# A change to a kernel

A Trainium2 kernel in Tile for eight cores. Each change is traced through the code before it is run; then its result is given, and at the end why.

## The inputs

From the reference program:

~~~python
kernel_name = 'mk_flamingo_gated_d2_seqx_r4_c59b8e'
~~~

The reference program's inputs, by name, type and shape, before any split over the cores:

~~~text
x: bfloat16 [8, 256, 256]
ctx_1024: bfloat16 [8, 77, 256]
g_xattn: bfloat16 [2]
g_ffn: bfloat16 [2]
L0_ffn_W_r: bfloat16 [256, 256]
L0_ffn_W_k: bfloat16 [256, 256]
L0_ffn_W_v: bfloat16 [256, 256]
L0_ffn_mu_r: bfloat16 [256]
L0_ffn_mu_k: bfloat16 [256]
L1_xattn_w_q: bfloat16 [256, 256]
L1_xattn_b_q: bfloat16 [256]
L1_xattn_w_kv: bfloat16 [256, 512]
L1_xattn_b_kv: bfloat16 [512]
L1_xattn_w_out: bfloat16 [256, 256]
L1_xattn_b_out: bfloat16 [256]
L1_ffn_Wg: bfloat16 [8, 256]
L1_ffn_W1: bfloat16 [8, 1024, 256]
L1_ffn_b1: bfloat16 [8, 1024]
L1_ffn_Wo: bfloat16 [256, 512]
L1_ffn_bo: bfloat16 [256]
~~~

## The kernel

This version passes the check below.

~~~python
from contextlib import ExitStack
from concourse import mybir
from concourse.kernels.custom_comms.operand import get_peer_info
from concourse.libnrt import PhysicalAddress, logical_to_physical_core_id
BF = mybir.dt.bfloat16
F32 = mybir.dt.float32
ALU = mybir.AluOpType
ACT = mybir.ActivationFunctionType
AX = mybir.AxisListType
ET = mybir.EngineType
AB = (4, 6)
PAD = -3e38
KCH = 116
CH_HEADS = ((0, 2), (1, 3), (3, 2), (4, 2))
def input_shard_spec():
    s = ("core_a", "core_b", "hbm")
    return {"x": (s, None, None), "ctx_1024": (s, None, None)}
def kernel(tc, ins, outs):
    nc = tc.nc
    out = outs[0]
    V, S, P, T = nc.vector, nc.scalar, nc.gpsimd, nc.tensor
    with ExitStack() as es:
        cp = es.enter_context(tc.sbuf_pool(name="const", bufs=1))
        wp = es.enter_context(tc.sbuf_pool(name="work", bufs=2))
        pp = es.enter_context(tc.psum_pool(name="ps", bufs=1))
        def big(shape, b, dt=F32, name="big"):
            return pp.tile(shape, dt, name=f"{name}{b}", tag=f"big{b}", bufs=3)
        tp = [pp.tile([128, 8, 128], BF, name=f"tp{b}", tag=f"tp{b}", bufs=1) for b in range(2)]
        tpf = [t[:].rearrange("p a b -> p (a b)").bitcast(F32).rearrange("p (a b) -> p a b", b=128) for t in tp]
        def tpp(n, b):
            return tp[b][:, 0:n, :]
        def keep_warm(cols, n, b):
            for _ in range(n):
                T.matmul(tpf[b][:, 0 : cols // 128], ident[:],
                         ident[:].unsqueeze(1).to_broadcast([128, cols // 128, 128]), start=True, stop=True)
        man = ExitStack()
        man.enter_context(tc.manual_schedule(engines={ET.Pool, ET.DVE, ET.Activation, ET.PE}))
        x = cp.tile([128, 2, 256], BF, name="x")
        ctxn = cp.tile([77, 256], BF, name="ctxn")
        g4 = cp.tile([128, 4], BF, name="g4")
        vecs = cp.tile([128, 128], BF, name="vecs")
        vmu = cp.tile([6, 128], BF, name="vmu")
        rows = cp.tile([1, 512], BF, name="rows")
        wq = cp.tile([128, 2, 3, 128], BF, name="wq")
        bqr = cp.tile([3, 128], BF, name="bqr")
        wkv = cp.tile([128, 2, 512], BF, name="wkv")
        wout = cp.tile([128, 2, 256], BF, name="wout")
        bo8 = cp.tile([8, 256], BF, name="bo8")
        WrT = cp.tile([128, 2, 256], BF, name="WrT")
        WkT = cp.tile([128, 2, 256], BF, name="WkT")
        WvT = cp.tile([128, 2, 256], BF, name="WvT")
        WoT = cp.tile([128, 4, 256], BF, name="WoT")
        W1T = [cp.tile([128, 2, 1024], BF, name=f"W1T{e}") for e in range(8)]
        every = [cp.tile([128, 7, 256], BF, name=f"every{b}") for b in range(2)]
        yo = [cp.tile([128, 256], BF, name=f"yo{b}") for b in range(2)]
        ident = cp.tile([128, 128], BF, name="ident")
        mask = cp.tile([128, 6], BF, name="mask")
        maskv = cp.tile([128, 4, 6], BF, name="maskv")
        dum = cp.tile([1, 1], F32, name="dum")
        mhalf = cp.tile([128, 1], F32, name="mhalf")
        ones = cp.tile([1, 128], BF, name="ones")
        sel3 = cp.tile([3, 3, 128], BF, name="sel3")
        xn2T = cp.tile([128, 2, 257], BF, name="xn2T")
        sts = [cp.tile([128, 9], F32, name=f"sts{b}") for b in range(2)]
        qa = [cp.tile([128, 3, 128], BF, name=f"qa{b}") for b in range(2)]
        mpad = [cp.tile([128, 3, 128], BF, name=f"mpad{b}") for b in range(2)]
        Kblk = cp.tile([128, 3, 4 * KCH], BF, name="Kblk")
        Vblk = cp.tile([KCH, 12, 3, 17], BF, name="Vblk")
        Lpad = cp.tile([128, 2, 14], F32, name="Lpad")
        V.memset(dum[:], 0.0)
        V.memset(ident[:], 1.0)
        V.memset(mask[:], 0.25)
        V.memset(maskv[:], 1.0)
        for b in range(2):
            V.memset(sts[b][:, 6:8], 0.0)
            V.memset(sts[b][:, 8:9], 256 * 1e-5)
        V.memset(mhalf[:], -0.5)
        V.memset(ones[:], 1.0)
        V.memset(xn2T[:, :, 0:1], 0.0)
        V.memset(wq[:, :, 2, 64:96], 0.0)
        V.memset(wq[:, :, :, 96:128], 0.0)
        V.memset(bqr[:], 0.0)
        xin = ins["x"][0].rearrange("(b p) d -> p b d", p=128)
        nc.sync.dma_start(out=x[:, 0, :], in_=xin[:, 0, :])
        S.dma_start(out=ctxn[:], in_=ins["ctx_1024"][0])
        nc.sync.dma_start(out=x[:, 1, :], in_=xin[:, 1, :])
        S.dma_start(out=vmu[0:2, :], in_=ins["L0_ffn_mu_r"][:].rearrange("(a b) -> a b", b=128))
        S.dma_start(out=vmu[2:4, :], in_=ins["L0_ffn_mu_k"][:].rearrange("(a b) -> a b", b=128))
        S.activation(dum[:], dum[:], ACT.Gelu)
        S.dma_start(out=wkv[:], in_=ins["L1_xattn_w_kv"][:, :].rearrange("(c p) n -> p c n", p=128))
        nc.sync.dma_start(out=vmu[4:6, :], in_=ins["L1_xattn_b_kv"][256:512].rearrange("(a b) -> a b", b=128))
        nc.sync.dma_start_transpose(out=WkT[:], in_=ins["L0_ffn_W_k"][:, :])
        nc.sync.dma_start_transpose(out=WrT[:], in_=ins["L0_ffn_W_r"][:, :])
        nc.sync.dma_start(out=rows[:, 0:256], in_=ins["L1_xattn_b_kv"][0:256].unsqueeze(0))
        nc.sync.dma_start_transpose(out=WvT[:], in_=ins["L0_ffn_W_v"][:, :])
        nc.sync.dma_start(out=wout[:], in_=ins["L1_xattn_w_out"][:, :].rearrange("(c p) n -> p c n", p=128))
        nc.sync.dma_start(out=rows[:, 256:512], in_=ins["L1_xattn_b_out"][:].unsqueeze(0))
        wqi = ins["L1_xattn_w_q"][:, :].rearrange("(c p) n -> p c n", p=128)
        for c in range(2):
            nc.sync.dma_start(out=wq[:, c, 0:2, 0:96], in_=wqi[:, c, 0:192].rearrange("p (j d) -> p j d", j=2))
        nc.sync.dma_start(out=wq[:, :, 2, 0:64], in_=wqi[:, :, 192:256])
        nc.sync.dma_start(out=bqr[0:2, 0:96], in_=ins["L1_xattn_b_q"][0:192].rearrange("(j d) -> j d", j=2))
        nc.sync.dma_start(out=bqr[2:3, 0:64], in_=ins["L1_xattn_b_q"][192:256].unsqueeze(0))
        for e in range(8):
            nc.sync.dma_start_transpose(out=W1T[e][:], in_=ins["L1_ffn_W1"][e])
        nc.sync.dma_start_transpose(out=WoT[:], in_=ins["L1_ffn_Wo"][:, :])
        P.affine_select(out=ident[:], in_=ident[:], pattern=[[-1, 128]], compare_op=ALU.is_equal,
                        fill=0.0, base=0, channel_multiplier=1)
        P.dma_start(out=g4[:, 0:2], in_=ins["g_xattn"][:].partition_broadcast(128))
        P.dma_start(out=g4[:, 2:4], in_=ins["g_ffn"][:].partition_broadcast(128))
        P.affine_select(out=mask[:], in_=mask[:], pattern=[[-16, 6]], compare_op=ALU.is_ge,
                        fill=0.0, base=0, channel_multiplier=1)
        P.affine_select(out=mask[:], in_=mask[:], pattern=[[16, 6]], compare_op=ALU.is_ge,
                        fill=0.0, base=15, channel_multiplier=-1)
        tg = cp.tile([128, 4], F32, name="tg")
        hgf0 = cp.tile([128, 1], F32, name="hgf0")
        tgx0, tgx1, tgf1 = tg[:, 0:1], tg[:, 1:2], tg[:, 3:4]
        ctxT = cp.tile([128, 2, 77], BF, name="ctxT")
        ctxR = cp.tile([128, 2, 4 * KCH], BF, name="ctxR")
        vT = cp.tile([128, 68], F32, name="vT")
        bvT = cp.tile([128, 2], BF, name="bvT")
        WgT = cp.tile([128, 16], BF, name="WgT")
        omu = cp.tile([128, 4], F32, name="omu")
        Wr1 = cp.tile([128, 2, 256], BF, name="Wr1")
        Wr2 = cp.tile([128, 2, 256], BF, name="Wr2")
        Wk1 = cp.tile([128, 2, 256], BF, name="Wk1")
        Wk2 = cp.tile([128, 2, 256], BF, name="Wk2")
        crow = cp.tile([1, 256], BF, name="crow")
        x1 = [cp.tile([128, 256], F32, name=f"x1_{b}") for b in range(2)]
        x2 = [cp.tile([128, 256], F32, name=f"x2_{b}") for b in range(2)]
        x3 = [cp.tile([128, 256], F32, name=f"x3_{b}") for b in range(2)]
        xn4T = cp.tile([128, 2, 256], BF, name="xn4T")
        comb = cp.tile([128, 2, 8], BF, name="comb")
        m8 = cp.tile([128, 2, 8], F32, name="m8")
        sn = cp.tile([128, 2, 8], F32, name="sn")
        def prep_ctx():
            pt = tp[1][:, 0:2, :]
            for c in range(2):
                T.transpose(pt[:, c, 0:77], ctxn[:, 128 * c : 128 * c + 128], ident[0:77, 0:77])
            return lambda: V.tensor_copy(ctxT[:], pt[:, :, 0:77])
        def prep_mu():
            pt = tp[0][:, 0, :]
            T.transpose(pt[:, 0:6], vmu[:], ident[0:6, 0:6])
            V.tensor_copy(vT[:, 0:4], pt[:, 0:4])
            V.tensor_copy(bvT[:], pt[:, 4:6])
            V.tensor_scalar(omu[:], vT[:, 0:4], -1.0, 1.0, ALU.mult, ALU.add)
        def prep_wk():
            for c in range(2):
                S.activation(Wk2[:, c], WkT[:, c], ACT.Copy, scale=omu[:, 2 + c : 3 + c])
            S.activation(Wk1[:, 1], WkT[:, 1], ACT.Copy, scale=vT[:, 3:4])
        def prep_wr():
            for c in range(2):
                V.tensor_scalar(Wr1[:, c], WrT[:, c], vT[:, c : c + 1], None, ALU.mult)
                V.tensor_scalar(Wr2[:, c], WrT[:, c], omu[:, c : c + 1], None, ALU.mult)
        def prep_tanh():
            S.activation(tg[:], g4[:], ACT.Tanh)
        def prep_sel():
            P.tensor_copy(Kblk[96:102, 0:2, 0:462].rearrange("p j (h k) -> p j h k", k=77),
                          ident[96:102, 96:102].unsqueeze(1).unsqueeze(3).to_broadcast([6, 2, 6, 77]))
            P.tensor_copy(Kblk[96:102, 2, 0:308].rearrange("p (h k) -> p h k", k=77),
                          ident[96:102, 96:100].unsqueeze(2).to_broadcast([6, 4, 77]))
            P.affine_select(out=maskv[:], in_=maskv[:], pattern=[[KCH, 4], [-77, 6]], compare_op=ALU.is_ge,
                            fill=0.0, base=0, channel_multiplier=1)
            P.affine_select(out=maskv[:], in_=maskv[:], pattern=[[-KCH, 4], [77, 6]], compare_op=ALU.is_ge,
                            fill=0.0, base=76, channel_multiplier=-1)
        def late_dmas():
            P.dma_start(out=vecs[0:64, :], in_=ins["L1_ffn_b1"][:, :].rearrange("e (a b) -> (e a) b", b=128))
            P.dma_start(out=vecs[64:80, :], in_=ins["L1_ffn_Wg"][:, :].rearrange("e (a b) -> (e a) b", b=128))
            P.dma_start(out=bo8[:], in_=ins["L1_ffn_bo"][:].partition_broadcast(8))
        def prep_vecs():
            pt = tp[0][:, 0, :]
            T.transpose(pt[:, 0:80], vecs[0:80, :], ident[0:80, 0:80])
        def prep_vecs_copy():
            pt = tp[0][:, 0, :]
            V.tensor_copy(vT[:, 4:68], pt[:, 0:64])
            V.tensor_copy(WgT[:], pt[:, 64:80])
        def prep_pads():
            V.memset(Kblk[:, 0:2, 462:464], 0.0)
            V.memset(Kblk[:, 2, 308:464], 0.0)
            V.memset(Kblk[64:96, 2, 0:308], 0.0)
            V.memset(Lpad[:, :, 8:14], PAD)
        def prep_ctxr():
            V.memset(ctxR[:, :, 462:464], 0.0)
            V.tensor_copy(ctxR[:, :, 0:462].rearrange("p c (h k) -> p c h k", k=77),
                          ctxT[:].unsqueeze(2).to_broadcast([128, 2, 6, 77]))
        kps = []
        def prep_k():
            for j in range(3):
                n = 96 if j < 2 else 64
                kp = big([96, 77], 1)
                for c in range(2):
                    T.matmul(kp[0:n], wkv[:, c, 96 * j : 96 * j + n], ctxT[:, c, :], start=(c == 0), stop=False)
                T.matmul(kp[0:n], rows[:, 96 * j : 96 * j + n], ones[:, 0:77], start=False, stop=True)
                kps.append(kp)
        def prep_kblk():
            for j in range(3):
                n = 96 if j < 2 else 64
                kp = kps[j]
                nh = n // 16
                ks = wp.tile([96, 77], BF, name="ks", tag="ks", bufs=3)
                S.copy(ks[0:n], kp[0:n])
                P.tensor_tensor(Kblk[0:n, j, 0 : 77 * nh].rearrange("p (h k) -> p h k", k=77),
                                ks[0:n].unsqueeze(1).to_broadcast([n, nh, 77]),
                                mask[0:n, 0:nh].unsqueeze(2).to_broadcast([n, nh, 77]), ALU.mult)
        vs = [cp.tile([KCH, 288], BF, name=f"vs{cc}") for cc in range(4)]
        def prep_v(cc):
            vp = big([KCH, 256], cc % 2)
            for c in range(2):
                T.matmul(vp[:], ctxR[:, c, KCH * cc : KCH * cc + KCH], wkv[:, c, 256:512],
                         start=(c == 0), stop=(c == 1))
            return lambda: S.copy(vs[cc][:, 0:256], vp[:])
        def prep_vblk(cc):
            h0, nh = CH_HEADS[cc]
            vsj = vs[cc][:].rearrange("p (j h d) -> p j h d", j=3, d=16)
            vbj = Vblk[:].rearrange("p (j i) h d -> p j i h d", i=4)
            groups = ((0, 3, nh),) if cc < 2 else ((0, 2, nh), (2, 3, 1)) if cc == 2 else ((0, 2, nh),)
            for j0, j1, n in groups:
                mk = maskv[0:KCH, cc, h0 : h0 + n].unsqueeze(1).to_broadcast([KCH, j1 - j0, n])
                dst = vbj[:, j0:j1, cc, 0:n]
                P.tensor_tensor(dst[:, :, :, 0:16], vsj[:, j0:j1, h0 : h0 + n, :],
                                mk.unsqueeze(3).to_broadcast([KCH, j1 - j0, n, 16]), ALU.mult)
                P.tensor_copy(dst[:, :, :, 16], mk)
        def prep_cb():
            cps = big([1, 256], 0)
            for c in range(2):
                T.matmul(cps[:], bvT[:, c : c + 1], wout[:, c, :], start=(c == 0), stop=False)
            T.matmul(cps[:], ones[:, 0:1], rows[:, 256:512], start=False, stop=True)
            return lambda: S.copy(crow[:], cps[:])
        class Block:
            def __init__(self, b):
                self.b = b
            def bn(self, src, nm):
                self.src, self.nm = src, nm
                V.bn_stats(sts[self.b][:, 0:6], src)
            def ag(self):
                b, nm = self.b, self.nm
                self.mv = wp.tile([128, 2], F32, name=f"mv{nm}{b}", tag=f"mv{b}", bufs=2)
                self.rs = wp.tile([128, 1], F32, name=f"rs{nm}{b}", tag=f"rs{b}", bufs=2)
                V.bn_aggr(self.mv[:], sts[b][:])
                P.tensor_tensor(self.rs[:], self.mv[:, 1:2], mhalf[:], ALU.pow)
            def lx(self):
                b, nm = self.b, self.nm
                self.xn = wp.tile([128, 256], BF, name=f"xn{nm}{b}", tag=f"xn{b}", bufs=2)
                V.tensor_scalar(self.xn[:], self.src, self.mv[:, 0:1], self.rs[:], ALU.subtract, ALU.mult)
            def lt(self, dst=None):
                b = self.b
                pt = tpp(2, b)
                for c in range(2):
                    T.transpose(pt[:, c, :], self.xn[:, 128 * c : 128 * c + 128], ident[:])
                if dst is None:
                    self.xT = wp.tile([128, 2, 128], BF, name="xT", tag=f"xT{b}")
                    dst = self.xT[:]
                S.copy(dst, pt)
            def a2(self):
                b = self.b
                self.h = big([77, 128], b)
                for c in range(2):
                    T.matmul(self.h[:], ctxT[:, c, :], self.xT[:, c, :], start=(c == 0), stop=(c == 1))
                self.ge = wp.tile([77, 128], F32, name="ge", tag=f"ge{b}")
                S.activation(self.ge[:], self.h[:], ACT.Gelu)
            def a3(self):
                b = self.b
                self.g = wp.tile([77, 128], BF, name="g", tag=f"g{b}")
                V.tensor_tensor(self.g[:], self.ge[:], self.h[:], ALU.mult)
                self.y = big([128, 256], b)
                T.matmul(self.y[:], self.g[:], ctxn[:], start=True, stop=True)
            def a4(self):
                b = self.b
                V.scalar_tensor_tensor(x1[b][:], self.y[:], tgx0, x[:, b, :], ALU.mult, ALU.add)
            def b1(self):
                self.o = 1 + 128 * self.b
                self.lt(xn2T[:, :, self.o : self.o + 128])
            def b2a(self):
                b, o = self.b, self.o
                kT = big([128, 2, 128], b)
                for dc in range(2):
                    i = 0
                    for W, oo in ((Wk2, o - 1), (Wk1, o)):
                        for c in range(2):
                            T.matmul(kT[:, dc, :], W[:, c, 128 * dc : 128 * dc + 128], xn2T[:, c, oo : oo + 128],
                                     start=(i == 0), stop=(i == 3))
                            i += 1
                self.kr = wp.tile([128, 2, 128], BF, name="kr", tag=f"kr{b}")
                S.activation(self.kr[:], kT[:], ACT.Relu)
            def b2b(self):
                b, o = self.b, self.o
                r = big([128, 256], b)
                i = 0
                for c in range(2):
                    for W, oo in ((Wr1, o), (Wr2, o - 1)):
                        T.matmul(r[:], xn2T[:, c, oo : oo + 128], W[:, c, :], start=(i == 0), stop=(i == 3))
                        i += 1
                self.sr = wp.tile([128, 256], F32, name="sr", tag=f"sr{b}")
                S.activation(self.sr[:], r[:], ACT.Tanh, scale=0.5)
            def b3(self):
                b = self.b
                ka = wp.tile([128, 2, 128], BF, name="ka", tag=f"ka{b}")
                V.tensor_tensor(ka[:], self.kr[:], self.kr[:], ALU.mult)
                self.v = big([128, 256], b)
                for c in range(2):
                    T.matmul(self.v[:], ka[:, c, :], WvT[:, c, :], start=(c == 0), stop=(c == 1))
            def b4a(self):
                self.tmp = wp.tile([128, 256], F32, name="tmp", tag=f"tmp{self.b}")
                V.scalar_tensor_tensor(self.tmp[:], self.sr[:], 1.0, self.v[:], ALU.add, ALU.mult)
            def b4b(self):
                b = self.b
                V.scalar_tensor_tensor(x2[b][:], self.tmp[:], hgf0[:], x1[b][:], ALU.mult, ALU.add)
            def b5(self):
                b = self.b
                self.qp = big([128, 3, 128], b)
                T.matmul(self.qp[:], bqr[:], sel3[:], start=True, stop=False)
            def c2(self):
                self.c2a()
                self.c2b()
            def c2a(self):
                b = self.b
                for j in range(3):
                    for c in range(2):
                        T.matmul(self.qp[:, j, :], wq[:, c, j, :], self.xT[:, c, :], start=False,
                                 stop=(j == 2 and c == 1))
                S.copy(qa[b][:, 0], self.qp[:, 0])
                self.s, self.mt, self.sT = [], None, []
            def c2b(self):
                S.copy(qa[self.b][:, 1:3], self.qp[:, 1:3])
            def c2s(self, j):
                nh = 6 if j < 2 else 4
                s = big([128, 6, 77], self.b)
                T.matmul(s[:, 0:nh, :], qa[self.b][0:96, j, :], Kblk[0:96, j, 0 : 77 * nh], start=True, stop=True)
                self.s.append((s, nh))
            def red(self, j):
                s, nh = self.s[j]
                V.tensor_reduce(mpad[self.b][:, j, 96 : 96 + nh], s[:, 0:nh, :], AX.X, ALU.max, negate=True)
            def mtr(self, j):
                b = self.b
                if j == 0:
                    self.mt = tpp(3, b)
                T.transpose(self.mt[:, j, :], mpad[b][:, j, :], ident[:])
            def mcp(self, j):
                nh = 6 if j < 2 else 4
                (S.copy if self.b == 0 else V.tensor_copy)(qa[self.b][96 : 96 + nh, j], self.mt[96 : 96 + nh, j])
            def c4(self, j):
                b = self.b
                if j == 0:
                    self.PT = wp.tile([KCH, 11, 128], BF, name="PT", tag=f"PT{b}")
                n = 4 if j < 2 else 3
                sT = big([KCH, 4, 128], b)
                for i in range(n):
                    T.matmul(sT[:, i, :], Kblk[0:102, j, KCH * i : KCH * i + KCH], qa[b][0:102, j, :],
                             start=True, stop=True)
                S.activation(self.PT[:, 4 * j : 4 * j + n, :], sT[:, 0:n, :], ACT.Exp)
            def av(self, j):
                if j == 0:
                    self.ov = big([128, 16, 17], self.b)
                for i in range(4 if j < 2 else 3):
                    h0, n = CH_HEADS[i]
                    if j == 2:
                        n = min(n, 4 - h0)
                    parts = ((0, n),) if i == 0 else ((0, 1), (1, n)) if n > 1 else ((0, 1),)
                    for lo, hi in parts:
                        T.matmul(self.ov[:, 6 * j + h0 + lo : 6 * j + h0 + hi, :], self.PT[:, 4 * j + i, :],
                                 Vblk[:, 4 * j + i, lo:hi, :], start=(j == 0 and i == 0), stop=(j == 2 and i == 2))
            def c5rc(self):
                self.rc = wp.tile([128, 16], F32, name="rc", tag=f"rc{self.b}")
                V.reciprocal(self.rc[:], self.ov[:, :, 16])
            def c5y(self):
                self.y = big([128, 256], self.b)
                T.matmul(self.y[:], ones[:], crow[:], start=True, stop=False)
            def c5a(self):
                b = self.b
                rc = self.rc
                att = wp.tile([128, 16, 16], BF, name="att", tag=f"att{b}")
                at = att[:].rearrange("p h d -> p (h d)")
                self.pt = tpp(2, b)
                for c in range(2):
                    hs = slice(8 * c, 8 * c + 8)
                    V.tensor_tensor(att[:, hs], self.ov[:, hs, 0:16],
                                    rc[:, hs].unsqueeze(2).to_broadcast([128, 8, 16]), ALU.mult)
                    T.transpose(self.pt[:, c, :], at[:, 128 * c : 128 * c + 128], ident[:])
            def c5b(self):
                b = self.b
                aT = wp.tile([128, 2, 128], BF, name="aT", tag=f"aT{b}")
                (S.copy if b == 0 else V.tensor_copy)(aT[:], self.pt)
                self.aT = aT
            def c5c(self):
                aT = self.aT
                for c in range(2):
                    T.matmul(self.y[:], aT[:, c, :], wout[:, c, :], start=False, stop=(c == 1))
            def c6(self):
                b = self.b
                V.scalar_tensor_tensor(x3[b][:], self.y[:], tgx1, x2[b][:], ALU.mult, ALU.add)
            def d2(self):
                b = self.b
                lg = big([128, 8], b)
                for c in range(2):
                    T.matmul(lg[:], xn4T[:, c, 128 * b : 128 * b + 128],
                             WgT[:].rearrange("p (e c) -> p c e", c=2)[:, c, :], start=(c == 0), stop=(c == 1))
                self.lg = lg
            def d3(self):
                b, lg = self.b, self.lg
                V.max(m8[:, b, :], lg[:])
                V.tensor_copy(Lpad[:, b, 0:8], lg[:])
                V.memset(m8[:, b, 2:8], PAD)
                S.activation(sn[:, b, :], Lpad[:, b, 0:8], ACT.Sigmoid, bias=m8[:, b, 0:1], scale=-1.0)
        X, Y = Block(0), Block(1)
        prep_pads()
        prep_pads()
        P.tensor_copy(sel3[:], ident[0:3, 0:3].unsqueeze(2).to_broadcast([3, 3, 128]))
        X.bn(x[:, 0, :], "a"), X.ag()
        Y.bn(x[:, 1, :], "a"), Y.ag()
        late_dmas()
        prep_sel()
        keep_warm(512, 5, 0)
        ctx_copy = prep_ctx()
        X.lx()
        ctx_copy()
        Y.lx()
        keep_warm(512, 1, 0)
        keep_warm(256, 1, 0)
        X.lt()
        for b in range(2):
            V.memset(mpad[b][:], 0.0)
        keep_warm(256, 1, 1)
        Y.lt()
        X.a2()
        keep_warm(256, 1, 0)
        Y.a2()
        prep_tanh()
        S.activation(dum[:], dum[:], ACT.Exp)
        keep_warm(256, 1, 0)
        X.a3()
        keep_warm(512, 1, 1)
        Y.a3()
        X.a4()
        X.bn(x1[0][:], "b")
        prep_mu()
        X.ag()
        Y.a4()
        V.tensor_scalar(Wk1[:, 0], WkT[:, 0], vT[:, 2:3], None, ALU.mult)
        prep_wk()
        keep_warm(512, 3, 1)
        prep_k()
        keep_warm(512, 1, 1)
        X.lx()
        Y.bn(x1[1][:], "b")
        Y.ag()
        X.b1()
        prep_kblk()
        keep_warm(512, 1, 1)
        prep_wr()
        Y.lx()
        X.b2a()
        Y.b1()
        prep_vecs()
        X.b2b(), X.b3()
        V.tensor_scalar(hgf0[:], tg[:, 2:3], 0.5, None, ALU.mult)
        prep_vecs_copy()
        prep_ctxr()
        Y.b2a(), Y.b2b()
        X.b4a(), X.b4b()
        Y.b3()
        X.bn(x2[0][:], "c"), X.ag()
        prep_v(0)()
        prep_v(1)()
        prep_v(2)()
        crow_copy = prep_cb()
        Y.b4a(), Y.b4b()
        X.lx()
        Y.bn(x2[1][:], "c"), Y.ag()
        X.lt()
        X.b5()
        crow_copy()
        prep_v(3)()
        prep_vblk(0)
        X.c2()
        Y.b5()
        Y.lx()
        Y.lt()
        X.c2s(0), X.c2s(1), X.c2s(2)
        Y.c2a()
        for cc in range(1, 4):
            prep_vblk(cc)
        for b in range(2):
            P.memset(every[b][:], 0.0)
        X.red(0)
        X.mtr(0), X.mcp(0)
        Y.c2b()
        Y.c2s(0)
        X.red(1)
        X.mtr(1), X.mcp(1)
        X.c4(0)
        Y.c2s(1)
        X.red(2)
        X.mtr(2), X.mcp(2)
        X.c4(1)
        Y.c2s(2)
        Y.red(0), Y.red(1)
        X.c4(2)
        Y.mtr(0), Y.mcp(0)
        keep_warm(512, 1, 0)
        Y.red(2)
        Y.mtr(1), Y.mcp(1)
        Y.c4(0)
        keep_warm(256, 1, 0)
        Y.mtr(2)
        Y.c4(1)
        Y.mcp(2)
        X.av(0), X.av(1)
        Y.c4(2)
        X.av(2)
        X.c5rc()
        Y.av(0)
        keep_warm(512, 1, 0)
        Y.av(1)
        X.c5y()
        Y.av(2)
        X.c5a()
        Y.c5rc()
        X.c5b()
        S.activation(dum[:], dum[:], ACT.Sigmoid)
        keep_warm(512, 1, 1)
        Y.c5y()
        X.c5c()
        Y.c5a()
        keep_warm(512, 1, 0)
        Y.c5b()
        X.c6()
        X.bn(x3[0][:], "d")
        Y.c5c()
        keep_warm(512, 4, 1)
        Y.c6()
        X.ag()
        Y.bn(x3[1][:], "d")
        Y.ag()
        X.lx()
        X.lt(xn4T[:, :, 0:128])
        keep_warm(512, 1, 1)
        X.d2()
        Y.lx()
        X.d3()
        top = cp.tile([128, 2, 14], F32, name="top")
        num = cp.tile([128, 2, 8], F32, name="num")
        ex = cp.tile([128, 2, 8], F32, name="ex")
        s12 = cp.tile([128, 2], F32, name="s12")
        Z = cp.tile([128, 2], F32, name="Z")
        rd = cp.tile([128, 2], F32, name="rd")
        def gating(b):
            c = slice(b, b + 1)
            return [
                lambda: V.match_replace(top[:, b, :], m8[:, b, :], Lpad[:, b, :], -PAD),
                lambda: V.tensor_scalar(top[:, b, 0:8], top[:, b, 0:8], -PAD, None, ALU.is_ge),
                lambda: V.reciprocal(ex[:, b], sn[:, b]),
                lambda: V.scalar_tensor_tensor(num[:, b], ex[:, b], -1.0, top[:, b, 0:8], ALU.add, ALU.mult,
                                               accum_out=s12[:, c]),
                lambda: V.tensor_scalar(ex[:, b], ex[:, b], -1.0, 0.0, ALU.add, ALU.add, accum_out=Z[:, c]),
                lambda: V.scalar_tensor_tensor(rd[:, c], Z[:, c], 1e-9, s12[:, c], ALU.mult, ALU.add),
                lambda: V.reciprocal(rd[:, c], rd[:, c]),
                lambda: V.tensor_scalar(comb[:, b], num[:, b], rd[:, c], None, ALU.mult),
            ]
        combB = cp.tile([128, 8, 256], BF, name="combB")
        combS = cp.tile([128, 2, 2], F32, name="combS")
        combT = cp.tile([8, 2, 128], BF, name="combT")
        def comb_bcast(qs):
            for q in qs:
                cb = tpf[q % 2].rearrange("p (a b) c -> p a (b c)", a=2)
                for i in range(2):
                    for b in range(2):
                        T.matmul(cb[:, i, 128 * b : 128 * b + 128],
                                 comb[:, b, 2 * q + i : 2 * q + i + 1].to_broadcast([128, 128]), ident[:],
                                 start=True, stop=True)
                S.copy(combB[:, 2 * q : 2 * q + 2, :], cb)
        def comb_t():
            ct = tpp(2, 1)[0:8]
            for b in range(2):
                T.transpose(ct[:, b, :], comb[:, b, :], ident[:])
            S.copy(combT[:], ct)
        u = [cp.tile([128, 4, 256], BF, name=f"u{e}") for e in range(6)]
        acc = u[0]
        ys = [t.rearrange("p a b -> p (a b)")[:, 0:256] for t in tpf]
        def cbe(e, n):
            return combB[:, e, :].unsqueeze(1).to_broadcast([128, n, 256])
        def moe_tiles():
            tiles = []
            for cc in range(2):
                pb = big([128, 2, 256], cc)
                pa = big([128, 2, 256], cc)
                tiles.append((pb, pa))
            return tiles
        def moe_mm(e, tiles, ccs=(0, 1), halves=(1, 0)):
            for cc in ccs:
                for half in halves:
                    dst = tiles[cc][1 - half]
                    for i in range(2):
                        off = 512 * half + 128 * (2 * cc + i)
                        for c in range(2):
                            T.matmul(dst[:, i, :], W1T[e][:, c, off : off + 128], xn4T[:, c, :],
                                     start=(c == 0), stop=(c == 1))
        def new_sg():
            return [wp.tile([128, 2, 256], BF, name="sg", tag="sg", bufs=6) for _ in range(2)]
        def moe_act(e, tiles, sgs, ccs=(0, 1)):
            for cc in ccs:
                for i in range(2):
                    ch = 2 * cc + i
                    S.activation(sgs[cc][:, i, :], tiles[cc][0][:, i, :], ACT.Sigmoid,
                                 bias=vT[:, 4 + 8 * e + 4 + ch : 4 + 8 * e + 5 + ch])
            ab = None
            if e in AB and 1 in ccs:
                ab = wp.tile([128, 2, 256], BF, name="ab", tag="ab", bufs=3)
                for i in range(2):
                    S.activation(ab[:, i, :], tiles[1][1][:, i, :], ACT.Identity,
                                 bias=vT[:, 4 + 8 * e + 2 + i : 4 + 8 * e + 3 + i])
            return ab
        def moe_glu(e, tiles, sgs, t, ch):
            V.scalar_tensor_tensor(t[:, ch, :], tiles[ch // 2][1][:, ch % 2, :],
                                   vT[:, 4 + 8 * e + ch : 5 + 8 * e + ch], sgs[ch // 2][:, ch % 2, :],
                                   ALU.add, ALU.mult)
        def new_t():
            return wp.tile([128, 4, 256], BF, name="t", tag="t", bufs=6)
        def moe_dve(e, tiles, sgs, ab):
            t = new_t()
            for ch in range(2 if ab is not None else 4):
                moe_glu(e, tiles, sgs, t, ch)
            if e == 6:
                add_acc(4)
            if ab is not None:
                V.tensor_tensor(t[:, 2:4, :], ab[:], sgs[1][:], ALU.mult)
            return t
        def weigh(e, t):
            for b in range(2):
                bs = slice(128 * b, 128 * b + 128)
                w_ = P.tensor_tensor(u[e][:, :, bs], t[:, :, bs],
                                     combB[:, e, bs].unsqueeze(1).to_broadcast([128, 4, 128]), ALU.mult)
            return w_
        def add_acc(e, b=None):
            bs = slice(0, 256) if b is None else slice(128 * b, 128 * b + 128)
            V.tensor_tensor(acc[:, :, bs], acc[:, :, bs], u[e][:, :, bs], ALU.add)
        def to_y(dst, src, b, start):
            for ch in range(4):
                T.matmul(dst, src[:, ch, 128 * b : 128 * b + 128], WoT[:, ch, :], start=(start and ch == 0),
                         stop=(ch == 3))
        ts = {}
        sg0, ts[0] = [new_sg()[0] for _ in range(2)], new_t()
        t0 = [[big([128, 4, 128], b) for _ in range(2)] for b in range(2)]
        gx, gy = gating(0), gating(1)
        def mm0(b, half):
            for ch in range(4):
                off = 512 * half + 128 * ch
                for c in range(2):
                    T.matmul(t0[b][1 - half][:, ch, :], W1T[0][:, c, off : off + 128],
                             xn4T[:, c, 128 * b : 128 * b + 128], start=(c == 0), stop=(c == 1))
        def sig0(b, ch):
            S.activation(sg0[b][:].rearrange("p a (b c) -> p (a b) c", c=128)[:, ch, :], t0[b][0][:, ch, :],
                         ACT.Sigmoid, bias=vT[:, 8 + ch : 9 + ch])
        def glu0(b, ch):
            V.scalar_tensor_tensor(ts[0][:, ch, 128 * b : 128 * b + 128], t0[b][1][:, ch, :], vT[:, 4 + ch : 5 + ch],
                                   sg0[b][:].rearrange("p a (b c) -> p (a b) c", c=128)[:, ch, :],
                                   ALU.add, ALU.mult)
        def run(steps):
            for f in steps:
                f()
        Y.lt(xn4T[:, :, 128:256])
        mm0(0, 1)
        sig0(0, 0)
        sig0(0, 1)
        mm0(0, 0)
        sig0(0, 2)
        sig0(0, 3)
        run(gx[:6])
        Y.d2()
        Y.d3()
        run(gx[6:7])
        run(gy[:1])
        run(gx[7:])
        run(gy[1:2])
        glu0(0, 0)
        mm0(1, 1)
        mm0(1, 0)
        for ch in range(4):
            sig0(1, ch)
        run(gy[2:3])
        glu0(0, 1)
        run(gy[3:5])
        glu0(0, 2)
        run(gy[5:6])
        run(gy[6:7])
        run(gy[7:])
        glu0(0, 3)
        V.tensor_scalar(combS[:], comb[:, :, 6:8], tgf1, None, ALU.mult)
        for ch in range(4):
            glu0(1, ch)
        for e in range(1, 8):
            tiles = moe_tiles()
            sgs = new_sg()
            if e == 1:
                moe_mm(e, tiles, (0,))
                moe_act(e, tiles, sgs, (0,))
                moe_mm(e, tiles, (1,), (1,))
                comb_bcast((0,))
                moe_mm(e, tiles, (1,), (0,))
                ab = moe_act(e, tiles, sgs, (1,))
            elif e in (2, 3):
                moe_mm(e, tiles, (0,))
                moe_act(e, tiles, sgs, (0,))
                comb_bcast((e - 1,))
                moe_mm(e, tiles, (1,))
                ab = moe_act(e, tiles, sgs, (1,))
            else:
                moe_mm(e, tiles)
                ab = moe_act(e, tiles, sgs)
            if e == 4:
                comb_t()
            ts[e] = moe_dve(e, tiles, sgs, ab)
            if e < 7:
                last_pool = weigh(e - 1, ts[e - 1])
            if 3 <= e < 6:
                add_acc(e - 2)
            if e == 6:
                add_acc(5, 0)
        y6, y7 = ([big([128, 256], b) for b in range(2)] for _ in range(2))
        z = [cp.tile([128, 256], F32, name=f"z{b}") for b in range(2)]
        for b in range(2):
            to_y(y6[b][:], ts[6], b, True)
        add_acc(5, 1)
        for b in range(2):
            S.activation(z[b][:], y6[b][:], ACT.Copy, scale=combS[:, b, 0:1])
            P.tensor_tensor(z[b][:], z[b][:], x3[b][:], ALU.add)
            T.matmul(ys[b], combT[:, b, :], bo8[:], start=True, stop=False)
        for b in range(2):
            to_y(ys[b], acc, b, False)
            to_y(y7[b][:], ts[7], b, True)
            V.scalar_tensor_tensor(z[b][:], ys[b], tgf1, z[b][:], ALU.mult, ALU.add)
            V.scalar_tensor_tensor(yo[b][:], y7[b][:], combS[:, b, 1:2], z[b][:], ALU.mult, ALU.add)
        man.close()
        tc.hold_ready_signals([list(range(8))], last_pool.ins)
        with tc.collective(replica_groups=[list(range(8))], shared_outs=[every[0][:], every[1][:]], sems=2) as cc:
            for arm in tc.SwitchCoreId([ET.Pool], n=128):
                rank = arm.logical % 8
                base = arm.logical - rank
                def phys(r):
                    return PhysicalAddress.from_phys(
                        logical_to_physical_core_id(base + r, arm.node_id_4), node_id=arm.node_id_4)
                if rank:
                    to = get_peer_info(arm.pa, phys(0))
                    for b in range(2):
                        cc.remote_dma(every[b][:, rank - 1, :], yo[b][:], remote_sem=cc.sems[b],
                                      pid=to.peer_pid, routing_id=to.peer_routing_id,
                                      dma_engine_mask=to.peer_dma_mask)
                else:
                    cc.wait_entry_barrier(synchronizes=[])
                    inc = sum(get_peer_info(phys(r), arm.pa).peer_dma_mask.bit_count() for r in range(1, 8))
                    for b in range(2):
                        cc.wait_inc(cc.sems[b], inc, acquire=[every[b][:]])
        for b in range(2):
            eng = nc.sync if b == 0 else S
            ts_ = slice(128 * b, 128 * b + 128)
            eng.dma_start(out=out[0, ts_, :], in_=yo[b][:])
            eng.dma_start(out=out[1:8, ts_, :].rearrange("r p d -> p r d"), in_=every[b][:])
~~~

## The check

Each version is built for the chip and then run in the instruction-level simulator with its race detector on. The run must end, and the outputs must be finite and agree with the reference within bounds. A version can fail by a data race, a semaphore race, a deadlock, NaN or inf, wrong values, a read of memory that it has not written, or a refusal by the build. The simulator fills memory that was never written with NaN and refuses most reads of bytes that still belong to an earlier tile. Tile gives a tile its slot at its first write; tiles of one tag take their slots in the order in which the code first writes them, while other ready work may be reordered; a deadlock over slots is found when the kernel is built. The race detector takes semaphore waits and drains, with what follows from them, as order. Queue order serves between TensorE's matmuls and transposes, except in the row-tile case below; on another engine it does not order a compute instruction's write after an earlier compute instruction's read, whatever the distance. It also counts as data races, when nothing orders them, two engines on one PSUM bank and 32-partition quadrant, reads included; two matmuls from different row tiles of one tiling mode into one bank and quadrant; and two Pool instructions in which different Q7 cores both read or both write the same 16 partitions, the cores being counted from each operand's start partition. A wait on an engine's compute instruction covers its earlier compute instructions. Most reads of SBUF or PSUM bytes last written under another tensor's name are refused, padding included.

## Change 1, to the kernel above

~~~diff
--- before.py
+++ after.py
@@ -45,7 +45,7 @@
         bqr = cp.tile([3, 128], BF, name="bqr")
         wkv = cp.tile([128, 2, 512], BF, name="wkv")
         wout = cp.tile([128, 2, 256], BF, name="wout")
-        bo8 = cp.tile([8, 256], BF, name="bo8")
+        boB = cp.tile([128, 256], BF, name="boB")
         WrT = cp.tile([128, 2, 256], BF, name="WrT")
         WkT = cp.tile([128, 2, 256], BF, name="WkT")
         WvT = cp.tile([128, 2, 256], BF, name="WvT")
@@ -166,7 +166,7 @@
         def late_dmas():
             P.dma_start(out=vecs[0:64, :], in_=ins["L1_ffn_b1"][:, :].rearrange("e (a b) -> (e a) b", b=128))
             P.dma_start(out=vecs[64:80, :], in_=ins["L1_ffn_Wg"][:, :].rearrange("e (a b) -> (e a) b", b=128))
-            P.dma_start(out=bo8[:], in_=ins["L1_ffn_bo"][:].partition_broadcast(8))
+            P.dma_start(out=boB[:], in_=ins["L1_ffn_bo"][:].partition_broadcast(128))
         def prep_vecs():
             pt = tp[0][:, 0, :]
             T.transpose(pt[:, 0:80], vecs[0:80, :], ident[0:80, 0:80])
@@ -542,6 +542,8 @@
         ex = cp.tile([128, 2, 8], F32, name="ex")
         s12 = cp.tile([128, 2], F32, name="s12")
         Z = cp.tile([128, 2], F32, name="Z")
+        sc = cp.tile([128, 2], F32, name="sc")
+        boG = cp.tile([128, 256], F32, name="boG")
         rd = cp.tile([128, 2], F32, name="rd")
         def gating(b):
             c = slice(b, b + 1)
@@ -554,11 +556,10 @@
                 lambda: V.tensor_scalar(ex[:, b], ex[:, b], -1.0, 0.0, ALU.add, ALU.add, accum_out=Z[:, c]),
                 lambda: V.scalar_tensor_tensor(rd[:, c], Z[:, c], 1e-9, s12[:, c], ALU.mult, ALU.add),
                 lambda: V.reciprocal(rd[:, c], rd[:, c]),
-                lambda: V.tensor_scalar(comb[:, b], num[:, b], rd[:, c], None, ALU.mult),
+                lambda: V.tensor_scalar(comb[:, b], num[:, b], rd[:, c], 0.0, ALU.mult, ALU.add, accum_out=sc[:, c]),
             ]
         combB = cp.tile([128, 8, 256], BF, name="combB")
         combS = cp.tile([128, 2, 2], F32, name="combS")
-        combT = cp.tile([8, 2, 128], BF, name="combT")
         def comb_bcast(qs):
             for q in qs:
                 cb = tpf[q % 2].rearrange("p (a b) c -> p a (b c)", a=2)
@@ -568,11 +569,8 @@
                                  comb[:, b, 2 * q + i : 2 * q + i + 1].to_broadcast([128, 128]), ident[:],
                                  start=True, stop=True)
                 S.copy(combB[:, 2 * q : 2 * q + 2, :], cb)
-        def comb_t():
-            ct = tpp(2, 1)[0:8]
-            for b in range(2):
-                T.transpose(ct[:, b, :], comb[:, b, :], ident[:])
-            S.copy(combT[:], ct)
+        def add_bo(b):
+            P.scalar_tensor_tensor(x3[b][:], boG[:], sc[:, b : b + 1], x3[b][:], ALU.mult, ALU.add)
         u = [cp.tile([128, 4, 256], BF, name=f"u{e}") for e in range(6)]
         acc = u[0]
         ys = [t.rearrange("p a b -> p (a b)")[:, 0:256] for t in tpf]
@@ -637,6 +635,7 @@
             for ch in range(4):
                 T.matmul(dst, src[:, ch, 128 * b : 128 * b + 128], WoT[:, ch, :], start=(start and ch == 0),
                          stop=(ch == 3))
+        z = [cp.tile([128, 256], F32, name=f"z{b}") for b in range(2)]
         ts = {}
         sg0, ts[0] = [new_sg()[0] for _ in range(2)], new_t()
         t0 = [[big([128, 4, 128], b) for _ in range(2)] for b in range(2)]
@@ -657,6 +656,7 @@
         def run(steps):
             for f in steps:
                 f()
+        P.tensor_scalar(boG[:], boB[:], tgf1, None, ALU.mult)
         Y.lt(xn4T[:, :, 128:256])
         mm0(0, 1)
         sig0(0, 0)
@@ -670,6 +670,7 @@
         run(gx[6:7])
         run(gy[:1])
         run(gx[7:])
+        add_bo(0)
         run(gy[1:2])
         glu0(0, 0)
         mm0(1, 1)
@@ -683,6 +684,7 @@
         run(gy[5:6])
         run(gy[6:7])
         run(gy[7:])
+        add_bo(1)
         glu0(0, 3)
         V.tensor_scalar(combS[:], comb[:, :, 6:8], tgf1, None, ALU.mult)
         for ch in range(4):
@@ -703,11 +705,20 @@
                 comb_bcast((e - 1,))
                 moe_mm(e, tiles, (1,))
                 ab = moe_act(e, tiles, sgs, (1,))
+            elif e == 7:
+                moe_mm(e, tiles, (0,))
+                moe_mm(e, tiles, (1,), (1,))
+                ab = moe_act(e, tiles, sgs)
+                y6, y7 = ([big([128, 256], b) for b in range(2)] for _ in range(2))
+                for b in range(2):
+                    to_y(y6[b][:], ts[6], b, True)
+                    if b == 0:
+                        moe_mm(e, tiles, (1,), (0,))
+                    S.activation(z[b][:], y6[b][:], ACT.Copy, scale=combS[:, b, 0:1])
+                    P.tensor_tensor(z[b][:], z[b][:], x3[b][:], ALU.add)
             else:
                 moe_mm(e, tiles)
                 ab = moe_act(e, tiles, sgs)
-            if e == 4:
-                comb_t()
             ts[e] = moe_dve(e, tiles, sgs, ab)
             if e < 7:
                 last_pool = weigh(e - 1, ts[e - 1])
@@ -715,20 +726,16 @@
                 add_acc(e - 2)
             if e == 6:
                 add_acc(5, 0)
-        y6, y7 = ([big([128, 256], b) for b in range(2)] for _ in range(2))
-        z = [cp.tile([128, 256], F32, name=f"z{b}") for b in range(2)]
-        for b in range(2):
-            to_y(y6[b][:], ts[6], b, True)
         add_acc(5, 1)
         for b in range(2):
-            S.activation(z[b][:], y6[b][:], ACT.Copy, scale=combS[:, b, 0:1])
-            P.tensor_tensor(z[b][:], z[b][:], x3[b][:], ALU.add)
-            T.matmul(ys[b], combT[:, b, :], bo8[:], start=True, stop=False)
-        for b in range(2):
-            to_y(ys[b], acc, b, False)
+            if b == 0:
+                to_y(ys[0], acc, 0, True)
             to_y(y7[b][:], ts[7], b, True)
-            V.scalar_tensor_tensor(z[b][:], ys[b], tgf1, z[b][:], ALU.mult, ALU.add)
-            V.scalar_tensor_tensor(yo[b][:], y7[b][:], combS[:, b, 1:2], z[b][:], ALU.mult, ALU.add)
+        to_y(ys[1], acc, 1, True)
+        V.scalar_tensor_tensor(z[0][:], ys[0], tgf1, z[0][:], ALU.mult, ALU.add)
+        V.scalar_tensor_tensor(yo[0][:], y7[0][:], combS[:, 0, 1:2], z[0][:], ALU.mult, ALU.add)
+        V.scalar_tensor_tensor(z[1][:], y7[1][:], combS[:, 1, 1:2], z[1][:], ALU.mult, ALU.add)
+        V.scalar_tensor_tensor(yo[1][:], ys[1], tgf1, z[1][:], ALU.mult, ALU.add)
         man.close()
         tc.hold_ready_signals([list(range(8))], last_pool.ins)
         with tc.collective(replica_groups=[list(range(8))], shared_outs=[every[0][:], every[1][:]], sems=2) as cc:
~~~

### Trace

1. The hunks, in order.
- `bo8` [8,256] becomes `boB` [128,256] bf16. Its Pool DMA broadcasts to 128 partitions.
- New tiles are `sc` [128,2] and `boG` [128,256], both fp32.
- The last gating step gains `0.0, ALU.mult, ALU.add, accum_out=sc[:, c]`.
- `combT` and `comb_t` go. `add_bo(b)` arrives, a Pool in-place update of `x3[b]`.
- `z` is created earlier.
- `P.tensor_scalar(boG...)` stands before `Y.lt`. `add_bo(0)` follows `gx[7]` and `add_bo(1)` follows `gy[7]`.
- Expert 7 splits its matmuls and takes in `y6`, from tags `big0` and `big1`.
- The tail reorders `ys` (banks of `tp0`, `tp1`), `y7`, `z` and `yo`.

2. `boB`. Writer: `P.dma_start(out=boB[:], in_=...partition_broadcast(128))`, inside `late_dmas`. Its only reader is `P.tensor_scalar(boG[:], boB[:], tgf1, None, ALU.mult)`, much later in program order. `tgf1` is `tg[:, 3:4]`, written by `prep_tanh` before it. `bo8` had one reader, the removed matmul, so no dangling name remains. All operands start at partition 0 and lie in SBUF, so the ban on Pool touching PSUM is not met. In space, `boB` costs the same per partition as `bo8`. `boG` adds 1 KiB and `combT` gives back 512 B, so growth is small.

3. `sc`. Does the new gating step still produce the right `comb`? It computes `num*rd`, which is unchanged. The accumulator adds over the 8 experts, giving `sc[:, b]` = the sum of the weights before or after bf16 rounding, a difference of order 1e-3 relative at most. The scalars are a fp32 pointer and an immediate, so no pair of pointers has to share a dtype. The accumulator goes to a fp32 tile although `comb` is bf16, so the stored sum itself is not low precision. The form matches the `Z` step (`op1 = add`, then `accum_out`), whose accumulator needs no earlier memset. `gx[7]` writes column 0 and `gy[7]` column 1, each before its own `add_bo`. `add_bo(0)` may run while V writes column 1; those bytes are disjoint.

4. Algebra of the bias. Before: `ys` began with `combT` times `bo8`, whose eight rows are all `bo`. That gives (sum of comb)·bo, later multiplied by `tgf1`. Now `boG = bo*tgf1` and `x3 += boG*sc`, the same term. `z` then takes it through `P.tensor_tensor(z[b][:], z[b][:], x3[b][:], ALU.add)`. It is counted once, because `to_y(ys[b], acc, b, True)` now starts the group with no bias. The values close.

5. Does changing `x3[b]` in place damage another reader? The readers are `bn(x3[b])`, `lx` through `self.src`, and the later `z` add. `X.lx()` and `Y.lx()` both stand before `run(gx[:6])`, hence before either `add_bo`. Gating works on `xn4T`, not `x3`. The Pool write after the V reads crosses engines, and Tile tracks that as a WAR dependency and emits the wait. `X.c6` and `Y.c6` wrote all 256 columns under the same name.

6. Pool against Pool. `boG` is written by one Pool instruction and read by the next two; `x3` is written by `add_bo` and read by the `z` add. The Trainium skill's GPSIMD page warns that successive Pool instructions do not order different cores. Here every operand starts at partition 0 and spans 128, so core k stays on its own 16 partitions. Tile also tracks the RAW. In `add_bo` input and output `x3` have the identical access pattern, so each element is read before its own overwrite.

7. Is `scalar_tensor_tensor` legal on Pool? The operands are fp32 SBUF, one [128,1] fp32 scalar, with mult and add. The passing code uses Pool for `tensor_tensor`, not this form. The Trainium skill does not say whether Pool takes it or `tensor_scalar`; nothing about memory or dtype forbids it. This is a residual risk of a refusal, not a demonstrated one.

8. Expert 7, tag order.
- `big0` first writes: `pb0` and `pa0` from `moe_mm(e, tiles, (0,))`, then `y6[0]`, then `y7[0]`.
- `big1`: `pb1` from `moe_mm(e, tiles, (1,), (1,))`, then `pa1` from the call inside `b == 0`, then `y6[1]`, then `y7[1]`.

Does `moe_act` read `pa1` before it is written? It reads `tiles[cc][0]` only; the read of `tiles[1][1]` needs `e in AB`, and 7 is not in (4, 6). `moe_dve` reads `pa1` after the loop that wrote it. The reads close.

9. Slots, three per tag. Taking expert 6's `pb6`, `pa6` in two slots:
- `big0`: `pb7` takes the third, `pa7` the slot of `pb6` (released by sigmoids), `y6[0]` the slot of `pa6` (released by expert 6's glu).
- `big1`: the same, with `pa6`, for chunks 2 and 3, read by the Identity activations.

All of those are issued before expert 7. `y7[b]` takes the slot of `pb7`, released by expert 7's sigmoids.

Is there a cycle? PE stops at `to_y(y6[0], ts[6])` until V finishes `moe_dve(6)`. V needs there only expert 6's PE and ACT work, plus `u[4]` from Pool for `add_acc(4)`, all issued earlier. PE then writes `pa1`; V's glu chunks 2 and 3 wait on that. ACT waits at `z[0]` after it has finished expert 7's sigmoids. Pool waits on ACT for `z`, but `weigh(5)` sits ahead of it on Pool. No edge points back.

10. Banks. Each big tile is at most 2 KiB, six banks in all, with `tp0` and `tp1` the other two. `pa1` of expert 7 is written while ACT reads `y6[0]`: tags `big1` and `big0`, different banks. `y6[1]` follows likewise. Each group opens with `start=True` and no two open groups share a bank.

11. Removal of `comb_t`. It read `comb` and wrote `tp1`. The last users of the `tp` banks are now `comb_bcast((2,))` on `tp0` and `comb_bcast((1,))` on `tp1`, each followed by its `S.copy`. The `ys` matmuls come after these on the same tile name, so Tile holds them for the copies. `ys` needs no earlier contents: `to_y(..., True)` sets start on ch 0.

12. Tail. PE: `ys[0]`, `y7[0]`, `y7[1]`, `ys[1]`. `acc` half 0 is complete after `add_acc(5, 0)`, half 1 after `add_acc(5, 1)`, both earlier in V. V: `z0 = ys0*tgf1 + z0`, `yo0 = y7_0*c + z0`, `z1 = y7_1*c + z1`, `yo1 = ys1*tgf1 + z1`. Both sums are the old ones; half 1 only swaps its two additions. Each instruction has one PSUM tensor input. `ts[6]` is still live: `t` has six slots, and `ts[7]` reuses that of `ts[1]`, already weighed.

13. Collective. `last_pool` is still `weigh(5)`, since `e < 7` guards it. The memsets of `every` come well before it on Pool, and the Pool work added at expert 7 touches only `z` and `x3`. The semaphore counts and waits in `cc` are untouched.

14. Weighing. No race, cycle, unwritten read or changed value emerged. The riskiest new access is Pool's overwrite of `x3[b]` after V's reads; it closes because `Y.lx()` precedes both `add_bo` calls and Tile waits across engines. The residue is build legality of the Pool `scalar_tensor_tensor` and of the accumulator form beside a bf16 output. The forecast is a pass.

Verdict before the run: it passes the check (chance of passing: 80 in 100).

### Result

The version was refused by the build.

~~~text
ValueError: I-726: Engine Pool is invalid for TensorScalarPtr instruction. Must be DVE. A scalar_tensor_tensor runs only on the Vector engine (DVE), and the compiler refuses the program. Use nc.vector.scalar_tensor_tensor
~~~

## Trying a fix

Step 7 left this open: the refusal of engine Pool for TensorScalarPtr, instruction I-726, matches `P.scalar_tensor_tensor` in `add_bo`, which must be on DVE. The adjacent `P.tensor_scalar` with pointer `tgf1` is likely exposed to the message's broad first sentence, so both go to V.

~~~diff
--- before.py
+++ after.py
@@ -571,5 +571,5 @@
                 S.copy(combB[:, 2 * q : 2 * q + 2, :], cb)
         def add_bo(b):
-            P.scalar_tensor_tensor(x3[b][:], boG[:], sc[:, b : b + 1], x3[b][:], ALU.mult, ALU.add)
+            V.scalar_tensor_tensor(x3[b][:], boG[:], sc[:, b : b + 1], x3[b][:], ALU.mult, ALU.add)
         u = [cp.tile([128, 4, 256], BF, name=f"u{e}") for e in range(6)]
         acc = u[0]
@@ -657,5 +657,5 @@
             for f in steps:
                 f()
-        P.tensor_scalar(boG[:], boB[:], tgf1, None, ALU.mult)
+        V.tensor_scalar(boG[:], boB[:], tgf1, None, ALU.mult)
         Y.lt(xn4T[:, :, 128:256])
         mm0(0, 1)
~~~

Both forms already run on V in the passing kernel. All operands are SBUF tiles from partition 0. V now writes `sc` and `boG` before reading them, and overwrites `x3` after its own reads; Tile orders this as it does for `ex`. Pool's later `z` add waits for V. No slot or byte is added. The remaining risk is a second fault in expert 7's reordered slots or in the accumulator form, which looks small. Chance of passing: 88 in 100.

The patched version passed the check.

The pass confirms that the build takes `add_bo` on V, and it bears out steps 8 to 12 for the simulator; the patched version was not run on a chip. The patch cures the fault and gives up Pool's share of the bias work. The move of the `boG` line, not "adjacent" but standing before `Y.lt`, was not tested alone, so its need is unproven: the message's first sentence speaks of TensorScalarPtr instructions, and the only form that it names for the kernel's author is `scalar_tensor_tensor`.

## Why change 1 failed

The rule comes from the message: the fused `scalar_tensor_tensor` belongs to the Vector engine, and no shape, memory or dtype enters into it. Before the change, Pool issued no such form; the bias entered through the matmul of `combT` and `bo8`, and each `scalar_tensor_tensor` went through `V`. The later position of `add_bo(1)` plays no part in the refusal.

On a chip. The build refuses this version, so no program exists and nothing reaches a chip.

The trace in hindsight. Step 7 visited the deciding line and rightly named the risk of a refusal, but weighed it too lightly; the forecast of a pass in step 14 is what failed. Step 7 noted that Pool in the passing code uses `tensor_tensor` but not this form, then concluded that "nothing about memory or dtype forbids it" and left "a residual risk". The assumption was that an operation legal in its operands is legal on any engine with SBUF access. The printed code gave a hint: every `scalar_tensor_tensor` in the passing kernel, from `a4` to the last `yo`, is issued through `V`, while Pool's elementwise work is `tensor_tensor` and `tensor_copy`. That is only a hint, not a rule.

Step 14 lists the accumulator form beside a bf16 output as a second residue; the patched version keeps that line and passes. Step 9 says that V needs "only expert 6's PE and ACT work" and `u[4]` to finish `moe_dve(6)`. That leaves out one wait: with six slots, `ts[6]` takes the slot of `ts[0]`, so V's first write of it also waits for `weigh(0, ts[0])` on Pool. That work is issued at expert 1, so no cycle follows.

To carry over. When a change issues a fused operation such as `scalar_tensor_tensor` on Pool, check that this engine takes that instruction at all, apart from its operands: by the message it belongs to the Vector engine only, while plain `tensor_tensor` builds on Pool in the passing kernel.
